# A change to a kernel

A Trainium2 kernel in raw Bass. Each change is traced through the code before it is run; then its result is given, and at the end why.

## The inputs

The reference program's inputs, by name, type and shape:

~~~text
L0_attn_x: float32 [8, 512, 128]
L0_attn_w_qkv: float32 [384, 128]
L0_attn_b_qkv: float32 [384]
L0_attn_w_out: float32 [128, 128]
L0_attn_b_out: float32 [128]
L0_ffn_w_gate: float32 [352, 128]
L0_ffn_w_up: float32 [352, 128]
L0_ffn_w_down: float32 [128, 352]
L1_attn_slope_rate: float32 [8, 1, 1]
L1_attn_qkvu_w: float32 [512, 128]
L1_attn_qkvu_b: float32 [512]
L1_attn_out_w: float32 [128, 128]
L1_attn_out_b: float32 [128]
L1_attn_theta: float32 [8, 1, 16]
L1_ffn_w_gate: float32 [352, 128]
L1_ffn_w_up: float32 [352, 128]
L1_ffn_w_down: float32 [128, 352]
L2_attn_Wq: float32 [128, 128]
L2_attn_Wk: float32 [128, 128]
L2_attn_Wv: float32 [128, 128]
L2_attn_Wo: float32 [128, 128]
L2_attn_pek: float32 [257, 8]
L2_attn_pev: float32 [257, 8]
L2_ffn_wqkv: float32 [2, 128, 1536]
L2_ffn_q_scale: float32 [2, 64]
L2_ffn_k_scale: float32 [2, 64]
L2_ffn_wo: float32 [2, 512, 128]
L2_ffn_ln_g: float32 [2, 128]
L2_ffn_ln_b: float32 [2, 128]
L2_ffn_w1: float32 [2, 128, 682]
L2_ffn_b1: float32 [2, 682]
L2_ffn_w2: float32 [2, 341, 128]
L2_ffn_b2: float32 [2, 128]
L3_attn_wq: float32 [128, 128]
L3_attn_bq: float32 [128]
L3_attn_wu: float32 [128, 128]
L3_attn_bu: float32 [128]
L3_ffn_router_w: float32 [8, 128]
L3_ffn_w1: float32 [8, 128, 512]
L3_ffn_w2: float32 [8, 512, 128]
~~~

## The kernel

This version passes the check below. Parts that the changes do not touch are left out, as marked.

~~~python
from contextlib import ExitStack
import numpy as np
import concourse.bass as bass
from concourse import mybir
F32 = mybir.dt.float32
BF16 = mybir.dt.bfloat16
I32 = mybir.dt.int32
U32 = mybir.dt.uint32
ALU = mybir.AluOpType
ACT = mybir.ActivationFunctionType
AX = mybir.AxisListType
P = 128
B, S, D = 8, 512, 128
NT = B * S // P
TB = S // P
# ... lines 16 to 20 left out
LQ = 64
# ... lines 22 to 36 left out
    def sb(self, name, shape, dt=F32):
        return self.stack.enter_context(self.nc.sbuf_tensor(f"{self.stage}_{name}", shape, dt))
    def ps(self, name, shape, dt=F32):
# ... lines 40 to 97 left out
        loaded = s.sem("loaded")
# ... lines 99 to 107 left out
        mean, var, t1, rstd = (s.sb(n, [P, NT]) for n in ("mean", "var", "t1", "rstd"))
        ring = s.sb("ring", [P, 2, TB, P])
        pt = s.ps("pt", [P, 2, TB * P])
        var_ready, sd_ready = s.sem("var_ready"), s.sem("sd_ready")
# ... lines 112 to 195 left out
        loaded = [s.sem("loaded0"), s.sem("loaded1")]
        turned, copied = s.sem("turned"), s.sem("copied")
# ... lines 198 to 219 left out
def softmax_heads(nc, stage, ident, qd3, kd3, out_d, mode, masks=None, extra=None, vall=None, skew=None):
# ... lines 221 to 224 left out
    with Scope(nc, stage) as s:
# ... lines 226 to 231 left out
        PTS = s.sb("PTS", [P, 2, 4, NPT, S])
# ... lines 233 to 242 left out
        scores_ready, max_ready, probs_ready = s.sem("scores_ready"), s.sem("max_ready"), s.sem("probs_ready")
        pt_ready, pt_by_dve, pt_by_act = s.sem("pt_ready"), s.sem("pt_by_dve"), s.sem("pt_by_act")
        v_read, v_ready, vr_ready = s.sem("v_read"), s.sem("v_ready"), s.sem("vr_ready")
        pv_done, o_copied = s.sem("pv_done"), s.sem("o_copied")
# ... lines 247 to 249 left out
            RS = s.sb("RS", [P, 4, TB, P])
            PB = s.sb("PB", [P, 2, TB, P])
# ... lines 252 to 608 left out
        normed, y_ready, added = s.sem("normed"), s.sem("y_ready"), s.sem("added")
# ... lines 610 to 672 left out
        v_ready, v_copied = s.sem("v_ready"), s.sem("v_copied")
# ... lines 674 to 743 left out
def turned_attention(nc, stage, X, qd3, kd3, od, rd, w, bias, ident_bf, full, scale=1.0, vall=None, fixed=None,
                     mask=None, sel=None):
    KA = KR6 + (4 if fixed is not None else 0)
    KX = KA + MROWS
    with Scope(nc, stage) as s:
        QS, KS = s.sb("QS", [P, 2, 8 * S], BF16), s.sb("KS", [P, 2, 8 * S], BF16)
        PTS = s.sb("PTS", [P, 2, 4, TB, S])
# ... lines 751 to 759 left out
        loaded = [s.sem("loaded0"), s.sem("loaded1")]
        k_loaded, k_grouped = [s.sem("k_loaded0"), s.sem("k_loaded1")], s.sem("k_grouped")
        fixed_loaded, init_done = s.sem("fixed_loaded"), s.sem("init_done")
        scores_ready, max_ready, hilo = s.sem("scores_ready"), s.sem("max_ready"), s.sem("hilo")
        mt_ready, mt_copied = s.sem("mt_ready"), s.sem("mt_copied")
        mt_loaded = [s.sem("mt_loaded0"), s.sem("mt_loaded1")]
        st_ready, probs_ready, pv_done, o_copied = s.sem("st_ready"), s.sem("probs_ready"), s.sem("pv_done"), s.sem("o_copied")
# ... lines 767 to 772 left out
        normed, y_ready, added = s.sem("normed"), s.sem("y_ready"), s.sem("added")
# ... lines 774 to 787 left out
        END = 32 * (B - 1) + 54
# ... lines 789 to 798 left out
        def freed(kind, k):
            return {"s": max_ready, "m": mt_copied, "v": vr_ready, "y": added}[kind], k + 1
# ... lines 801 to 950 left out
            def scores(a):
                T, i = a // 8, a % 8
                p, j = i // 4, i % 4
                b, g = T // 4, q_cols(T % 4, p)
                if a % 32 == 0:
                    pe.wait_ge(loaded[b % 2], 16 * 2 * (b // 2 + 1))
                    if full:
                        pe.wait_ge(k_grouped, b + 1)
                    else:
                        pe.wait_ge(k_loaded[b % 2], 16 * 2 * (b // 2 + 1))
                w = width(j)
                both = slot("s", a)
                for par in range(2):
                    out = both[:, par, :]
                    x, y = (KS, QS) if full else (QS, KS)
                    last = pe.matmul(out[:, 0:w], cols(x, KA, b % 2, par, g, j * P, P), cols(y, KA, b % 2, par, g, 0, w),
                                     start=True, stop=full, skip_group_check=True)
                    if mask is not None:
                        rows = slice(64 * par, 64 * par + 64)
                        for v in range(2):
                            last = pe.matmul(out[:, w - P:w], mask[1][rows, v, :], mask[0][rows, v, :], start=False, stop=(v == 1),
                                             skip_group_check=True)
                last.then_inc(scores_ready, 1)
            def attend(n):
                T, kb = n // 4, n % 4
                pe.wait_ge(probs_ready, 2 * (8 * T + 2 * kb + 2))
                if kb == 0:
                    pe.wait_ge(vr_ready, T + 1)
                    if T >= 1:
                        pe.wait_ge(o_copied, T)
                q0 = 0 if full else kb * P
                for h in range(4):
                    last = pe.matmul(o_ps[32 * h:32 * h + 32, q0:S], VR[:, T % 2, h, kb, :], PTS[:, T % 2, h, kb, q0:S],
                                     start=(kb == 0), stop=(kb == TB - 1), skip_group_check=True)
                last.then_inc(pv_done, 1)
# ... lines 986 to 1089 left out
def bcast(ap, n):
    return bass.AP(ap.tensor, ap.offset, [list(d) for d in ap.ap] + [[0, n]])
# ... lines 1092 to 1099 left out
    dve.tensor_reduce(sc, blocks(x), AX.X, ALU.max, apply_absolute_value=True)
# ... lines 1101 to 1125 left out
        loaded, rounded, turned, copied = s.sem("loaded"), s.sem("rounded"), s.sem("turned"), s.sem("copied")
# ... lines 1127 to 1166 left out
        ht_ready, hqt_ready, y_ready, y_added = (s.sem(n) for n in ("ht_ready", "hqt_ready", "y_ready", "y_added"))
# ... lines 1168 to 1236 left out
def newton_rstd(dve, rstd, var, t):
    dve.tensor_tensor(t, rstd, rstd, ALU.mult)
    dve.drain()
    dve.tensor_tensor(t, t, var, ALU.mult)
    dve.drain()
    dve.tensor_scalar(t, t, -0.5, 1.5, ALU.mult, ALU.add)
    dve.drain()
    return dve.tensor_tensor(rstd, rstd, t, ALU.mult)
def linear_attention(nc, stage, X, XNT, ident, c, slope, theta, bias, out_bias, WT, WO):
    with Scope(nc, stage) as s:
# ... lines 1247 to 1259 left out
        KT = s.sb("KT", [P, 2, TB, P])
# ... lines 1261 to 1263 left out
        OB, UO, UT, SQ = s.sb("OB", [P, TB * P]), s.sb("UO", [P, TB * P]), s.sb("UT", [P, TB * P]), s.sb("SQ", [P, P])
# ... lines 1265 to 1397 left out
        def _(pe):
            pe.wait_ge(tables_b, 1)
            pe.sem_inc(vu_ready, 1)
            def batch(i, u):
# ... lines 1402 to 1407 left out
                for j in range(TB):
                    dst = vu_ps[:, j // 2, (j % 2) * 256:(j % 2) * 256 + 256]
# ... lines 1410 to 1434 left out
                for g in range(2):
                    pe.wait_ge(ed_ready, HL * b + 4 * g + 4)
                    for j in range(TB):
                        c0 = j * P + g * 64
# ... lines 1439 to 1456 left out
def relative_tables(nc, stage, ident, pek, pev, skew_base, skew_d, rel_k, rel_v):
    with Scope(nc, stage) as s:
# ... lines 1459 to 1464 left out
        loaded, less_far, turned, split, stored, stacked = (
            s.sem(n) for n in ("loaded", "less_far", "turned", "split", "stored", "stacked"))
# ... lines 1467 to 1501 left out
NE, EF = 8, 512
# ... lines 1503 to 1507 left out
def route(nc, stage, XNT, routerT, c, COEF):
    with Scope(nc, stage) as s:
# ... lines 1510 to 1552 left out
        def _(dve):
            def step(ins):
# ... lines 1555 to 1567 left out
            for k, v in enumerate((v1, v2)):
# ... lines 1569 to 1572 left out
                dve.tensor_tensor(OHs[k][:], iota, bcast(idx[:], NE), ALU.is_equal).then_inc(onehot_ready, 1)
# ... lines 1574 to 1593 left out
def experts(nc, stage, X, XNT, COEF, W1, W2):
    NF = EF // P
    with Scope(nc, stage) as s:
# ... lines 1597 to 1601 left out
        def _(pe):
            def up(b, e):
                for f in range(NF):
# ... lines 1605 to 1607 left out
                    pe.matmul(h_ps[:, f, :], W1[:, e, f * P:(f + 1) * P], XNT[:, ds(b * S, S)], start=True, stop=True).then_inc(h_ready, 1)
# ... lines 1609 to 1628 left out
        def _(act):
            def batch(b):
                for e in range(NE):
# ... lines 1632 to 1634 left out
                    for f in range(NF):
                        act.wait_ge(h_ready, NF * n + f + 1)
                        act.activation(HT[:, e % 2, f, :], h_ps[:, f, :], ACT.Gelu).then_inc(h_gelu, 1)
# ... lines 1638 to 1641 left out
        def _(dve):
            cf = COEF[:].rearrange("p t e -> p (t e)")
            with dve.Fori(0, B) as b:
                for e in range(NE):
                    dve.wait_ge(y_ready, NE * b + e + 1)
                    for j in range(TB):
                        xs = X[:, ds(4 * b + j, 1), :].rearrange("p a f -> p (a f)")
                        last = dve.scalar_tensor_tensor(xs, y_ps[:, e % 2, j * P:(j + 1) * P], cf[:, ds((4 * b + j) * NE + e, 1)], xs,
                                                        ALU.mult, ALU.add)
                    last.then_inc(y_added, 1)
                    dve.drain()
LOCH = 8
LHID = 341
LINNER = LOCH * 64
# ... lines 1656 to 1668 stand in the diff
        V = s.sb("V", [P, 2, TB, 2, LINNER])
        NRM, RN, NT1 = s.sb("NRM", [P, TB, 2, LOCH]), s.sb("RN", [P, TB, 2, LOCH]), s.sb("NT1", [P, TB, 2, LOCH])
        QT, KT = s.sb("QT", [P, 4, S]), s.sb("KT", [P, 4, LQ + S])
# ... lines 1672 to 1686 stand in the diff
        def heads(a):
            return a.rearrange("p (h d) -> p h d", h=LOCH)
        def over_heads(a, lo, n):
            return bass.AP(a.tensor, a.offset + lo, [list(a.ap[0]), [0, LOCH], [1, n]])
        def at(t, d):
            v = (t - d) // PERIOD
            return v if (t - d) % PERIOD == 0 and 0 <= v < NV else None
# ... lines 1694 to 1723 stand in the diff
                for q in range(4):
                    for blk in range(2):
                        for par in range(2):
                            r = slice(64 * par, 64 * par + 64)
                            last = pe.matmul(both[64 * blk:64 * blk + 64, par, q * P:(q + 1) * P],
# ... lines 1729 to 1744 stand in the diff
                pe.wait_ge(m["pt_dve"], n + 1)
                for q in range(4):
                    for blk in range(2):
                        for par in range(2):
                            h = 2 * q + par
                            last = pe.matmul(out[64 * par:64 * par + 64, q * P + LQ * blk:q * P + LQ * blk + LQ],
# ... lines 1751 to 1827 stand in the diff
                    last.then_inc(m["yt_ready"], 1)
        @block.sync
        def _(sp):
            loads = []
            for n in range(2):
                loads += [(WQKV[:, n, :], w["wqkv"][n]), (WO[:, n], w["wo"][n].rearrange("(c p) f -> p c f", p=P)), (W1[:, n, :], w["w1"][n]),
                          (B2[:, n:n + 1], column(w["b2"][n])), (GB[:, n, 0:1], column(w["ln_g"][n])), (GB[:, n, 1:2], column(w["ln_b"][n]))]
                for k, (c0, r) in enumerate(LCHUNKS):
                    loads += [(W2[0:r, n, k, :], w["w2"][n][c0:c0 + r, :])]
                    for i in range(2):
                        loads += [(B1[0:r, n, i, k:k + 1], column(w["b1"][n][i * LHID + c0:i * LHID + c0 + r]))]
            for dst, src in loads:
                sp.dma_start(dst, src).then_inc(m["loaded"], 16)
            sp.wait_ge(m["loaded"], 16 * len(loads))
# ... lines 1842 to 1848 stand in the diff
                        sp.wait_ge(m["o_ready"], TB * (v - 1))
                    sp.dma_start(V[64:P, v % 2, :, 1, :], V[0:64, v % 2, :, 0, :]).then_inc(v_shifted[v % 2], 16)
                    sp.dma_start(V[0:64, v % 2, 1:TB, 1, :], V[64:P, v % 2, 0:TB - 1, 0, :]).then_inc(v_shifted[v % 2], 16)
        @block.gpsimd
        def _(pool):
            pool.memset(HT[:], 0.0)
            pool.memset(KT[:], 0.0)
# ... lines 1856 to 1861 stand in the diff
            for t in range(END):
                v = at(t, 0)
                if v is not None:
                    if v >= 1:
                        pool.wait_ge(m["q_ready"], 12 * v)
                    if v >= B:
                        pool.wait_ge(m["y_done"], v - B + 1)
                    y = stream(v)
                    pool.tensor_copy(HT[0:64, :], y[0:64, :])
# ... lines 1871 to 1891 stand in the diff
                        pool.wait_ge(m["ce_ready"], v)
# ... lines 1893 to 1926 stand in the diff
                            if v >= 1:
                                dve.wait_ge(m["qkt_ready"], 2 * (TB * (v - 1) + j) + i + 1)
                            dve.tensor_tensor(heads(QK[:, j, i, :]), heads(raw), over_heads(TAB[:, v // B, i, 0, j, :], 0, 64), ALU.mult)
                            if n >= 2:
                                dve.wait_ge(m["added"], n - 1)
                            for half in range(2):
                                o, r = 32 * half, 32 - 32 * half
# ... lines 1934 to 1995 stand in the diff
                        to = YT[:, v * S:(v + 1) * S]
                    else:
# ... lines 1998 to 2004 stand in the diff
                    dve.tensor_tensor(x, ps[:, where["x", v], :], x, ALU.add).then_inc(m["x_done"], 1)
            dve.drain()
        @block.scalar
# ... lines 2008 to 2016 stand in the diff
                        if n >= 2:
                            act.wait_ge(m["pt_ready"], n - 1)
                        for h in range(LOCH):
# ... lines 2020 to 2088 stand in the diff
    return v.rearrange("(p a) -> p a", a=1)
def row(v):
    return v.rearrange("(a p) -> a p", a=1)
def token_tiles(a):
    return a.rearrange("b (j p) f -> p (b j) f", p=P)
# ... lines 2094 to 2098 left out
def causal_attention(nc, X, XNT, ident, cst, scratch, i):
    with Scope(nc, "a0") as s:
        W, bias, rows = s.sb("W", [P, 4, P]), s.sb("bias", [P, 2]), s.sb("rows", [1, 2, P])
# ... lines 2102 to 2154 left out
        qd, kd, od, _ = scratch
# ... lines 2156 to 2190 left out
def reshaped_attention(nc, X, XNT, ident, cst, scratch, i):
    with Scope(nc, "a3") as s:
        W, bias = s.sb("W", [P, 2, P]), s.sb("bias", [P, 1])
# ... lines 2194 to 2207 left out
def expert_layer(nc, X, XNT, ident, cst, i):
    with Scope(nc, "f3") as s:
        W1, W2 = s.sb("W1", [P, NE, EF]), s.sb("W2", [P, NE, EF // P, P])
# ... lines 2211 to 2218 left out
def network(nc, i, cst, out):
    with Scope(nc, "net") as s:
        X, XN, XNT = s.sb("X", [P, NT, P]), s.sb("XN", [P, NT, P]), s.sb("XNT", [P, B * S])
        ident = s.sb("ident", [P, P])
        turned = (nc.dram_tensor("query_rows_d", (B, KR6, H * S), BF16).ap(),
                  nc.dram_tensor("key_rows_d", (B, KR6, H * S), BF16).ap(),
                  nc.dram_tensor("heads_d", (B, H, HD + 1, S), F32).ap(), nc.dram_tensor("inverse_sums_d", (B, H, S), F32).ap())
# ... lines 2226 to 2267 left out
~~~

## The check

Each version is built for the chip and then run in the instruction-level simulator with its race detector on. The run must end, and the outputs must be finite and agree with the reference within bounds. A version can fail by a data race, a semaphore race, a deadlock, NaN or inf, wrong values, a read of memory that it has not written, or a refusal by the build. The simulator fills memory that was never written with NaN and refuses most reads of bytes that still belong to an earlier tile.

## Change 1, to the kernel above

~~~diff
--- before.py
+++ after.py
@@ -1656,13 +1656,34 @@
 LCHUNKS = [(0, P), (P, P), (2 * P, LHID - 2 * P)]
 NV = 2 * B
 PERIOD = 16
+PROJECT, TURN, ATTEND = 1, 16, 18
+OUT = ATTEND + 6 + 4 * (TB - 1) + 1
+NORM = OUT + 3
+FEED = NORM + 7
+END = PERIOD * (NV - 1) + FEED + 7
+RSQRT = float(0x5F3759DF)
+def rsqrt_seed(dve, y, x):
+    dve.tensor_scalar(y.bitcast(I32), x.bitcast(I32), 1, None, ALU.logical_shift_right)
+    dve.drain()
+    return dve.tensor_scalar(y.bitcast(I32), y.bitcast(I32), -1.0, RSQRT, ALU.mult, ALU.add)
+def rsqrt_steps(eng, y, x, t):
+    for _ in range(3):
+        eng.tensor_tensor(t, y, y, ALU.mult)
+        eng.drain()
+        eng.tensor_tensor(t, t, x, ALU.mult)
+        eng.drain()
+        eng.tensor_scalar(t, t, -0.5, 1.5, ALU.mult, ALU.add)
+        eng.drain()
+        last = eng.tensor_tensor(y, y, t, ALU.mult)
+        eng.drain()
+    return last
 def local_network(nc, stage, X, XNT, YT, ident, c, w):
     with Scope(nc, stage) as s:
         WQKV, WO = s.sb("WQKV", [P, 2, 3 * LINNER]), s.sb("WO", [P, 2, 4, P])
         W1, W2 = s.sb("W1", [P, 2, 2 * LHID]), s.sb("W2", [P, 2, 3, P])
         B1, B2, GB = s.sb("B1", [P, 2, 2, 3]), s.sb("B2", [P, 2]), s.sb("GB", [P, 2, 2])
         TAB = c["TAB"]
-        mean_of = s.sb("mean_of", [P, P])
+        centre, ones, mean_of = s.sb("centre", [P, P]), s.sb("ones", [P, P]), s.sb("mean_of", [P, 1])
         HT = s.sb("HT", [P, S])
         SQ, T2 = s.sb("SQ", [P, 2, LINNER]), s.sb("T2", [P, 2, LINNER])
         QK = s.sb("QK", [P, TB, 2, LINNER])
@@ -1672,15 +1693,15 @@
         MX, SM = s.sb("MX", [P, 2, LOCH]), s.sb("SM", [P, 2, LOCH])
         PB, PT = s.sb("PB", [P, 2, LOCH, P]), s.sb("PT", [P, 2, LOCH, P])
         OT, Y2 = s.sb("OT", [P, 4, S]), s.sb("Y2", [P, S])
-        H2, CE, H2N = s.sb("H2", [P, S]), s.sb("CE", [P, S]), s.sb("H2N", [P, S])
-        VE, RS = s.sb("VE", [P, S]), s.sb("RS", [P, S])
-        GE, FH = s.sb("GE", [P, 2, S]), s.sb("FH", [P, 3, S])
+        H2, VE, H2N = s.sb("H2", [P, S]), s.sb("VE", [P, S]), s.sb("H2N", [P, S])
+        VAR, RS, TN, DIAG = s.sb("VAR", [P, TB]), s.sb("RS", [P, TB]), s.sb("TN", [P, TB]), s.sb("DIAG", [P, TB, P])
+        GE, FH = s.sb("GE", [P, 3, S]), s.sb("FH", [P, 3, S])
         ps = s.ps("ps", [P, 8, S])
-        names = ("loaded", "weights_in", "zeros_made", "ht_ready", "q_ready", "sq_ready", "v_copied", "turned", "reduced", "added",
-                 "nrm_ready", "sd_ready", "rn_ready", "qk_scaled", "qkt_ready", "qkt_copied", "s_ready", "max_ready", "probs_ready",
-                 "normed", "pt_ready", "pt_act", "pt_dve", "o_ready", "o_copied", "wo_ready", "y2_ready", "h2_ready", "mean_ready",
-                 "ce_ready", "cs_ready", "var_ready", "ve_ready", "fsd_ready", "hn_ready", "g_ready", "gelu_ready", "fh_ready",
-                 "f_ready", "y_done", "yt_ready", "x_done")
+        names = ("loaded", "weights_in", "zeros_made", "gain_in", "shift_ready", "shift_in", "ht_ready", "q_ready", "sq_ready", "v_copied",
+                 "turned", "reduced", "added", "seed_ready", "rn_ready", "qk_scaled", "qkt_ready", "qkt_copied", "s_ready", "max_ready",
+                 "probs_ready", "normed", "pt_ready", "pt_act", "pt_dve", "o_ready", "o_copied", "wo_ready", "y2_ready", "h2_ready",
+                 "ce_ready", "cs_ready", "var_ready", "vseed_ready", "diag_ready", "rs_ready", "rs_copied", "hn_ready", "gate_ready", "gelu_ready",
+                 "up_ready", "fh_ready", "f_ready", "y_done", "yt_ready", "x_done")
         m = {n: s.sem(n) for n in names}
         v_shifted = [s.sem("v_shifted0"), s.sem("v_shifted1")]
         block = s.block()
@@ -1694,30 +1715,28 @@
         def stream(v):
             cols = slice(v % B * S, (v % B + 1) * S)
             return XNT[:, cols] if v < B else YT[:, cols]
-        END = PERIOD * (NV - 1) + 52
-        where, holder, turn = {}, {}, [0]
+        where = {}
         def freed(kind, v, a=0, i=0):
             n = 2 * (TB * v + a) + i + 1
-            return {"q": ((m["turned"], n),), "v": ((m["v_copied"], TB * v + a + 1),), "t": ((m["qkt_copied"], n),),
-                    "s": ((m["probs_ready"], TB * v + a + 1),), "pa": ((m["pt_act"], TB * v + a + 1),),
-                    "pd": ((m["pt_dve"], TB * v + a + 1),), "o": ((m["o_copied"], TB * v + a + 1),), "w": ((m["y2_ready"], v + 1),),
-                    "mean": ((m["ce_ready"], v + 1),), "var": ((m["ve_ready"], v + 1),), "gate": ((m["gelu_ready"], 3 * v + a + 1),),
-                    "up": ((m["fh_ready"], 3 * v + a + 1),), "f": ((m["y_done"], v + 1),), "x": ((m["x_done"], v - B + 1),)}[kind]
+            return {"q": (m["turned"], n), "v": (m["v_copied"], TB * v + a + 1), "t": (m["qkt_copied"], n),
+                    "s": (m["probs_ready"], TB * v + a + 1), "pa": (m["pt_act"], TB * v + a + 1),
+                    "pd": (m["pt_dve"], TB * v + a + 1), "o": (m["o_copied"], TB * v + a + 1), "w": (m["y2_ready"], v + 1),
+                    "ce": (m["hn_ready"], v + 1), "var": (m["vseed_ready"], v + 1), "rs": (m["rs_copied"], v + 1),
+                    "gate": (m["gelu_ready"], 3 * v + a + 1), "up": (m["fh_ready"], 3 * v + a + 1),
+                    "f": (m["y_done"], v + 1), "x": (m["x_done"], v - B + 1)}[kind]
         @block.tensor
         def _(pe):
-            def take(n, *key):
-                if n == 2 and turn[0] % 2:
-                    turn[0] += 1
-                for k in range(n):
-                    bank = (turn[0] + k) % 8
-                    for sem, count in freed(*holder[bank]) if bank in holder else ():
-                        pe.wait_ge(sem, count)
-                    holder[bank] = key
-                where[key] = turn[0] % 8
-                turn[0] += n
-                return ps[:, where[key], :] if n == 1 else ps[:, where[key]:where[key] + 2, :]
-            def scores(v, j):
-                both = take(2, "s", v, j)
+            holder, until = {}, [0] * 8
+            def take(n, t, *key):
+                bank = min(range(0, 8, n), key=lambda k: max(until[k:k + n]))
+                for k in range(bank, bank + n):
+                    if k in holder:
+                        pe.wait_ge(*freed(*holder[k]))
+                    holder[k], until[k] = key, t
+                where[key] = bank
+                return ps[:, bank, :] if n == 1 else ps[:, bank:bank + 2, :]
+            def scores(v, j, t):
+                both = take(2, t + 1, "s", v, j)
                 pe.wait_ge(m["qkt_copied"], 2 * (TB * v + j) + 2)
                 for par in range(2):
                     pe.matmul(both[:, par, :], c["ident_bf"][:], c["band"][:, 1 if j == 0 else 0, :], start=True, stop=True)
@@ -1729,16 +1748,16 @@
                                              QT[r, q, j * P + LQ * blk:j * P + LQ * blk + LQ], KT[r, q, j * P + LQ * blk:j * P + LQ * blk + P],
                                              start=False, stop=True, skip_group_check=True)
                 last.then_inc(m["s_ready"], 1)
-            def turn_probs(v, j):
+            def turn_probs(v, j, t):
                 n = TB * v + j
-                halves = take(1, "pa", v, j), take(1, "pd", v, j)
+                halves = take(1, t + 1, "pa", v, j), take(1, t + 1, "pd", v, j)
                 pe.wait_ge(m["normed"], n + 1)
                 for h in range(LOCH):
                     last = pe.transpose(halves[h // 4][:, (h % 4) * P:(h % 4 + 1) * P], PB[:, j % 2, h, :], ident[:])
                 last.then_inc(m["pt_ready"], 1)
-            def attend(v, j):
+            def attend(v, j, t):
                 n = TB * v + j
-                out = take(1, "o", v, j)
+                out = take(1, t + 1, "o", v, j)
                 if j == 0:
                     pe.wait_ge(v_shifted[v % 2], 32 * (v // 2 + 1))
                 pe.wait_ge(m["pt_act"], n + 1)
@@ -1751,77 +1770,89 @@
                                              V[:, v % 2, j, 1 - blk, 64 * h:64 * h + 64], PT[:, j % 2, 4 * par + q, LQ * blk:LQ * blk + LQ],
                                              start=True, stop=True)
                 last.then_inc(m["o_ready"], 1)
-            def project(v, j, i):
-                out = take(1, "v", v, j) if i == 2 else take(1, "q", v, j, i)
+            def project(v, j, i, t):
+                out = take(1, t + 1, "v", v, j) if i == 2 else take(1, t + 1, "q", v, j, i)
                 if j == 0 and i == 0:
                     pe.wait_ge(m["ht_ready"], v + 1)
                 pe.matmul(out, HT[:, j * P:(j + 1) * P], WQKV[:, v // B, i * LINNER:(i + 1) * LINNER], start=True, stop=True).then_inc(m["q_ready"], 1)
-            def turn_qk(v, j, i):
-                out = take(1, "t", v, j, i)
+            def turn_qk(v, j, i, t):
+                out = take(1, t + 1, "t", v, j, i)
                 pe.wait_ge(m["qk_scaled"], 2 * (TB * v + j) + i + 1)
                 for q in range(4):
                     last = pe.transpose(out[:, q * P:(q + 1) * P], QK[:, j, i, q * P:(q + 1) * P], ident[:])
                 last.then_inc(m["qkt_ready"], 1)
             pe.wait_ge(m["weights_in"], 1)
             pe.wait_ge(m["zeros_made"], 1)
+            for n in range(2):
+                for i in range(2):
+                    for k, (c0, r) in enumerate(LCHUNKS):
+                        last = pe.matmul(ps[0:r, 0, 6 * n + 3 * i + k:6 * n + 3 * i + k + 1], W1[:, n, i * LHID + c0:i * LHID + c0 + r], GB[:, n, 1:2],
+                                         start=True, stop=True)
+            last.then_inc(m["shift_ready"], 1)
+            pe.wait_ge(m["gain_in"], 1)
             for t in range(END):
                 for j in range(TB):
-                    v = at(t, 17 + 4 * j)
+                    for i in range(3):
+                        v = at(t, PROJECT + 3 * j + i)
+                        if v is not None:
+                            project(v, j, i, t)
+                for j in range(TB):
+                    v = at(t, ATTEND + 4 * j)
                     if v is not None:
-                        scores(v, j)
-                    v = at(t, 20 + 4 * j)
+                        scores(v, j, t)
+                    v = at(t, ATTEND + 3 + 4 * j)
                     if v is not None:
-                        turn_probs(v, j)
-                    v = at(t, 21 + 4 * j)
+                        turn_probs(v, j, t)
+                    v = at(t, ATTEND + 5 + 4 * j)
                     if v is not None:
-                        attend(v, j)
+                        attend(v, j, t)
                 for j in range(TB):
-                    v = at(t, 1 + 2 * j)
+                    v = at(t, TURN + j)
                     if v is not None:
-                        project(v, j, 0)
-                        project(v, j, 1)
-                    v = at(t, 2 + 2 * j)
-                    if v is not None:
-                        project(v, j, 2)
-                    v = at(t, 13 + j)
-                    if v is not None:
-                        turn_qk(v, j, 0)
-                        turn_qk(v, j, 1)
-                v = at(t, 34)
+                        turn_qk(v, j, 0, t)
+                        turn_qk(v, j, 1, t)
+                v = at(t, OUT)
                 if v is not None:
-                    out = take(1, "w", v)
+                    out = take(1, t + 1, "w", v)
                     pe.wait_ge(m["o_copied"], TB * (v + 1))
                     for q in range(4):
                         last = pe.matmul(out, WO[:, v // B, q, :], OT[:, q, :], start=(q == 0), stop=(q == 3))
                     last.then_inc(m["wo_ready"], 1)
-                v = at(t, 36)
+                v = at(t, NORM)
                 if v is not None:
-                    out = take(1, "mean", v)
+                    out = take(1, t + 6, "ce", v)
                     pe.wait_ge(m["h2_ready"], v + 1)
-                    pe.matmul(out, mean_of[:], H2[:], start=True, stop=True).then_inc(m["mean_ready"], 1)
-                v = at(t, 38)
+                    pe.matmul(out, centre[:], H2[:], start=True, stop=True).then_inc(m["ce_ready"], 1)
+                v = at(t, NORM + 2)
                 if v is not None:
-                    out = take(1, "var", v)
+                    out = take(1, t + 1, "var", v)
                     pe.wait_ge(m["cs_ready"], v + 1)
-                    pe.matmul(out, mean_of[:], VE[:], start=True, stop=True).then_inc(m["var_ready"], 1)
-                v = at(t, 46)
+                    for j in range(TB):
+                        last = pe.matmul(out[:, j:j + 1], VE[:, j * P:(j + 1) * P], mean_of[:], start=True, stop=True)
+                    last.then_inc(m["var_ready"], 1)
+                v = at(t, NORM + 5)
                 if v is not None:
-                    pe.wait_ge(m["hn_ready"], v + 1)
-                    for k, (c0, n) in enumerate(LCHUNKS):
-                        for i, kind in enumerate(("gate", "up")):
-                            out = take(1, kind, v, k)
-                            pe.matmul(out[0:n], W1[:, v // B, (1 - i) * LHID + c0:(1 - i) * LHID + c0 + n], H2N[:],
-                                      start=True, stop=True).then_inc(m["g_ready"], 1)
-                v = at(t, 48)
+                    out = take(1, t + 1, "rs", v)
+                    pe.wait_ge(m["diag_ready"], v + 1)
+                    pe.matmul(out, ones[:], DIAG[:].rearrange("p j f -> p (j f)"), start=True, stop=True).then_inc(m["rs_ready"], 1)
+                for step, kind in ((FEED, "gate"), (FEED + 1, "up")):
+                    v = at(t, step)
+                    if v is not None:
+                        pe.wait_ge(m["hn_ready"], v + 1)
+                        for k, (c0, n) in enumerate(LCHUNKS):
+                            out = take(1, t + 1, kind, v, k)
+                            cols = (LHID if kind == "gate" else 0) + c0
+                            pe.matmul(out[0:n], W1[:, v // B, cols:cols + n], H2N[:], start=True, stop=True).then_inc(m[f"{kind}_ready"], 1)
+                v = at(t, FEED + 3)
                 if v is not None:
-                    out = take(1, "f", v)
+                    out = take(1, t + 1, "f", v)
                     pe.wait_ge(m["fh_ready"], 3 * (v + 1))
                     for k, (c0, n) in enumerate(LCHUNKS):
                         last = pe.matmul(out, W2[0:n, v // B, k, :], FH[0:n, k, :], start=(k == 0), stop=(k == 2))
                     last.then_inc(m["f_ready"], 1)
-                v = at(t, 50)
+                v = at(t, FEED + 5)
                 if v is not None and v >= B:
-                    out = take(1, "x", v)
+                    out = take(1, t + 1, "x", v)
                     pe.wait_ge(m["y_done"], v + 1)
                     for j in range(TB):
                         last = pe.transpose(out[:, j * P:(j + 1) * P], Y2[:, j * P:(j + 1) * P], ident[:])
@@ -1842,7 +1873,7 @@
             sp.sem_inc(m["weights_in"], 1)
             sp.wait_ge(m["zeros_made"], 1)
             for t in range(END):
-                v = at(t, 10)
+                v = at(t, PROJECT + 13)
                 if v is not None:
                     sp.wait_ge(m["v_copied"], TB * (v + 1))
                     if v >= 2:
@@ -1856,6 +1887,8 @@
             pool.memset(H2[:], 0.0)
             pool.memset(V[0:64, :, 0, 1, :], 0.0)
             pool.memset(mean_of[:], 1.0 / D)
+            pool.memset(ones[:], 1.0)
+            pool.tensor_scalar(centre[:], ident[:], -1.0 / D, None, ALU.add)
             pool.drain()
             pool.sem_inc(m["zeros_made"], 1)
             pool.drain()
@@ -1871,21 +1904,24 @@
                     pool.tensor_copy(HT[64:P, 1:S], y[64:P, 0:S - 1]).then_inc(m["ht_ready"], 1)
                     pool.drain()
                 for j in range(TB):
-                    v = at(t, 2 + 2 * j)
+                    for i in range(2):
+                        v = at(t, PROJECT + 3 * j + i + 2)
+                        if v is not None:
+                            pool.wait_ge(m["turned"], 2 * (TB * v + j) + i + 1)
+                            pool.tensor_tensor(QK[:, j, i, :], QK[:, j, i, :], T2[:, i, :], ALU.add).then_inc(m["added"], 1)
+                            pool.drain()
+                v = at(t, TURN - 2)
+                if v is not None:
+                    pool.wait_ge(m["seed_ready"], v + 1)
+                    rsqrt_steps(pool, RN[:], NRM[:], NT1[:]).then_inc(m["rn_ready"], 1)
+                for j in range(TB):
+                    v = at(t, TURN - 1 + j)
                     if v is not None:
                         for i in range(2):
-                            n = 2 * (TB * v + j) + i + 1
-                            pool.wait_ge(m["turned"], n)
-                            pool.tensor_tensor(QK[:, j, i, :], QK[:, j, i, :], T2[:, i, :], ALU.add).then_inc(m["added"], 1)
+                            last = pool.tensor_tensor(heads(QK[:, j, i, :]), heads(QK[:, j, i, :]), bcast(RN[:, j, i, :], 64), ALU.mult)
+                            last.then_inc(m["qk_scaled"], 1)
                             pool.drain()
-                    v = at(t, 12 + j)
-                    if v is not None:
-                        if j == 0:
-                            pool.wait_ge(m["rn_ready"], v + 1)
-                        for i in range(2):
-                            pool.tensor_tensor(heads(QK[:, j, i, :]), heads(QK[:, j, i, :]), bcast(RN[:, j, i, :], 64), ALU.mult).then_inc(m["qk_scaled"], 1)
-                            pool.drain()
-                v = at(t, 35)
+                v = at(t, NORM - 1)
                 if v is not None:
                     pool.wait_ge(m["y2_ready"], v + 1)
                     if v >= 1:
@@ -1893,34 +1929,29 @@
                     pool.tensor_copy(H2[0:64, :], Y2[0:64, :])
                     pool.tensor_copy(H2[64:P, 1:S], Y2[64:P, 0:S - 1]).then_inc(m["h2_ready"], 1)
                     pool.drain()
+                v = at(t, NORM + 4)
+                if v is not None:
+                    pool.wait_ge(m["vseed_ready"], v + 1)
+                    rsqrt_steps(pool, RS[:], VAR[:], TN[:])
+                    if v >= 1:
+                        pool.wait_ge(m["rs_ready"], v)
+                    each = bass.AP(ident[:].tensor, ident[:].offset, [list(ident[:].ap[0]), [0, TB], [1, P]])
+                    pool.tensor_tensor(DIAG[:], each, bcast(RS[:], P), ALU.mult).then_inc(m["diag_ready"], 1)
+                    pool.drain()
         @block.vector
         def _(dve):
             dve.wait_ge(m["weights_in"], 1)
+            dve.wait_ge(m["shift_ready"], 1)
+            dve.tensor_tensor(B1[:].rearrange("p n i k -> p (n i k)"), B1[:].rearrange("p n i k -> p (n i k)"), ps[:, 0, 0:12], ALU.add)
+            for n in range(2):
+                last = dve.tensor_scalar(W1[:, n, :], W1[:, n, :], GB[:, n, 0:1], None, ALU.mult)
+            dve.drain()
+            dve.sem_inc(m["gain_in"], 1)
             for t in range(END):
                 for j in range(TB):
-                    v = at(t, 17 + 4 * j)
-                    if v is not None:
-                        dve.wait_ge(m["s_ready"], TB * v + j + 1)
-                        bank = where["s", v, j]
-                        dve.tensor_reduce(MX[:, j % 2, :], ps[:, bank:bank + 2, :].rearrange("p a (h k) -> p (a h) k", h=4), AX.X, ALU.max,
-                                          negate=True).then_inc(m["max_ready"], 1)
-                    v = at(t, 19 + 4 * j)
-                    if v is not None:
-                        dve.wait_ge(m["probs_ready"], TB * v + j + 1)
-                        dve.reciprocal(SM[:, j % 2, :], SM[:, j % 2, :])
-                        dve.drain()
-                        dve.tensor_tensor(PB[:, j % 2, :, :], PB[:, j % 2, :, :], bcast(SM[:, j % 2, :], P), ALU.mult).then_inc(m["normed"], 1)
-                    v = at(t, 20 + 4 * j)
-                    if v is not None:
-                        n = TB * v + j
-                        dve.wait_ge(m["pt_ready"], n + 1)
-                        if n >= 2:
-                            dve.wait_ge(m["o_ready"], n - 1)
-                        dve.tensor_copy(PT[:, j % 2, 4:8, :], ps[:, where["pd", v, j], :].rearrange("p (q t) -> p q t", q=4)).then_inc(m["pt_dve"], 1)
-                for j in range(TB):
-                    v = at(t, 1 + 2 * j)
-                    if v is not None:
-                        for i in range(2):
+                    for i in range(2):
+                        v = at(t, PROJECT + 3 * j + i + 1)
+                        if v is not None:
                             n = 2 * (TB * v + j) + i
                             raw = ps[:, where["q", v, j, i], :]
                             dve.wait_ge(m["sq_ready"], n + 1)
@@ -1934,62 +1965,65 @@
                                 last = dve.tensor_tensor(heads(T2[:, i, :])[:, :, o:o + 32], heads(raw)[:, :, r:r + 32],
                                                          over_heads(TAB[:, v // B, i, 1, j, :], o, 32), ALU.mult)
                             last.then_inc(m["turned"], 1)
-                    v = at(t, 2 + 2 * j)
+                            if v >= 1 and n % (2 * TB) == 0:
+                                dve.wait_ge(m["rn_ready"], v)
+                            dve.tensor_reduce(NRM[:, j, i, :], heads(SQ[:, i, :]), AX.X, ALU.add).then_inc(m["reduced"], 1)
+                for j in range(TB):
+                    v = at(t, ATTEND + 2 + 4 * j)
                     if v is not None:
-                        for i in range(2):
-                            n = 2 * (TB * v + j) + i + 1
-                            dve.wait_ge(m["sq_ready"], n)
-                            dve.tensor_reduce(NRM[:, j, i, :], heads(SQ[:, i, :]), AX.X, ALU.add).then_inc(m["reduced"], 1)
-                v = at(t, 10)
+                        dve.wait_ge(m["probs_ready"], TB * v + j + 1)
+                        dve.reciprocal(SM[:, j % 2, :], SM[:, j % 2, :])
+                        dve.drain()
+                        dve.tensor_tensor(PB[:, j % 2, :, :], PB[:, j % 2, :, :], bcast(SM[:, j % 2, :], P), ALU.mult).then_inc(m["normed"], 1)
+                    v = at(t, ATTEND + 4 + 4 * j)
+                    if v is not None:
+                        n = TB * v + j
+                        dve.wait_ge(m["pt_ready"], n + 1)
+                        if n >= 2:
+                            dve.wait_ge(m["o_ready"], n - 1)
+                        dve.tensor_copy(PT[:, j % 2, 4:8, :], ps[:, where["pd", v, j], :].rearrange("p (q t) -> p q t", q=4)).then_inc(m["pt_dve"], 1)
+                    v = at(t, ATTEND + 4 * j)
+                    if v is not None:
+                        dve.wait_ge(m["s_ready"], TB * v + j + 1)
+                        bank = where["s", v, j]
+                        dve.tensor_reduce(MX[:, j % 2, :], ps[:, bank:bank + 2, :].rearrange("p a (h k) -> p (a h) k", h=4), AX.X, ALU.max,
+                                          negate=True).then_inc(m["max_ready"], 1)
+                v = at(t, TURN - 2)
                 if v is not None:
                     dve.drain()
-                    dve.tensor_scalar(NRM[:], NRM[:], 1e-24, None, ALU.max).then_inc(m["nrm_ready"], 1)
-                v = at(t, 11)
-                if v is not None:
-                    dve.wait_ge(m["sd_ready"], v + 1)
-                    dve.reciprocal(RN[:], RN[:])
+                    dve.tensor_scalar(NRM[:], NRM[:], 1e-24, None, ALU.max)
                     dve.drain()
-                    newton_rstd(dve, RN[:], NRM[:], NT1[:])
-                    dve.drain()
-                    dve.sem_inc(m["rn_ready"], 1)
-                v = at(t, 34)
+                    if v >= 1:
+                        dve.wait_ge(m["qk_scaled"], 2 * TB * v)
+                    rsqrt_seed(dve, RN[:], NRM[:]).then_inc(m["seed_ready"], 1)
+                v = at(t, OUT + 1)
                 if v is not None:
                     dve.wait_ge(m["wo_ready"], v + 1)
                     if v >= B + 1:
                         dve.wait_ge(m["yt_ready"], v - B)
                     dve.tensor_tensor(Y2[:], ps[:, where["w", v], :], stream(v), ALU.add).then_inc(m["y2_ready"], 1)
-                v = at(t, 36)
-                if v is not None:
-                    dve.wait_ge(m["mean_ready"], v + 1)
-                    dve.tensor_tensor(CE[:], H2[:], ps[:, where["mean", v], :], ALU.subtract).then_inc(m["ce_ready"], 1)
-                v = at(t, 38)
+                v = at(t, NORM + 3)
                 if v is not None:
                     dve.wait_ge(m["var_ready"], v + 1)
-                    dve.tensor_scalar(VE[:], ps[:, where["var", v], :], 1e-5, None, ALU.add).then_inc(m["ve_ready"], 1)
-                v = at(t, 43)
+                    if v >= 1:
+                        dve.wait_ge(m["diag_ready"], v)
+                    dve.tensor_scalar(VAR[:], ps[:, where["var", v], 0:TB], 1e-5, None, ALU.add)
+                    dve.drain()
+                    rsqrt_seed(dve, RS[:], VAR[:]).then_inc(m["vseed_ready"], 1)
+                v = at(t, NORM + 6)
                 if v is not None:
-                    dve.wait_ge(m["fsd_ready"], v + 1)
-                    dve.reciprocal(RS[:], RS[:])
-                    dve.drain()
-                v = at(t, 44)
-                if v is not None:
-                    newton_rstd(dve, RS[:], VE[:], GE[:, 0, :])
-                    dve.drain()
-                    dve.tensor_tensor(CE[:], CE[:], RS[:], ALU.mult)
-                    dve.drain()
-                    if v >= 1:
-                        dve.wait_ge(m["g_ready"], 6 * v)
-                    dve.tensor_scalar(H2N[:], CE[:], GB[:, v // B, 0:1], GB[:, v // B, 1:2], ALU.mult, ALU.add).then_inc(m["hn_ready"], 1)
-                v = at(t, 47)
+                    dve.wait_ge(m["rs_copied"], v + 1)
+                    dve.tensor_tensor(H2N[:], ps[:, where["ce", v], :], H2N[:], ALU.mult).then_inc(m["hn_ready"], 1)
+                v = at(t, FEED + 2)
                 if v is not None:
                     for k, (c0, n) in enumerate(LCHUNKS):
                         dve.wait_ge(m["gelu_ready"], 3 * v + k + 1)
-                        dve.wait_ge(m["g_ready"], 6 * v + 2 * k + 2)
+                        dve.wait_ge(m["up_ready"], 3 * v + k + 1)
                         if v >= 1 and k == 0:
                             dve.wait_ge(m["f_ready"], v)
-                        dve.scalar_tensor_tensor(FH[0:n, k, :], ps[0:n, where["up", v, k], :], B1[0:n, v // B, 0, k:k + 1], GE[0:n, k % 2, :],
+                        dve.scalar_tensor_tensor(FH[0:n, k, :], ps[0:n, where["up", v, k], :], B1[0:n, v // B, 0, k:k + 1], GE[0:n, k, :],
                                                  ALU.add, ALU.mult).then_inc(m["fh_ready"], 1)
-                v = at(t, 48)
+                v = at(t, FEED + 4)
                 if v is not None:
                     dve.wait_ge(m["f_ready"], v + 1)
                     if v < B:
@@ -1998,7 +2032,7 @@
                         dve.wait_ge(m["h2_ready"], v + 1)
                         to = Y2[:]
                     dve.scalar_tensor_tensor(to, ps[:, where["f", v], :], B2[:, v // B:v // B + 1], Y2[:], ALU.add, ALU.add).then_inc(m["y_done"], 1)
-                v = at(t, 50)
+                v = at(t, FEED + 6)
                 if v is not None and v >= B:
                     dve.wait_ge(m["yt_ready"], v - B + 1)
                     x = X[:, TB * (v - B):TB * (v - B + 1), :].rearrange("p j f -> p (j f)")
@@ -2008,9 +2042,52 @@
         def _(act):
             act.wait_ge(m["weights_in"], 1)
             act.wait_ge(m["zeros_made"], 1)
+            act.wait_ge(m["gain_in"], 1)
             for t in range(END):
                 for j in range(TB):
-                    v = at(t, 18 + 4 * j)
+                    for i in range(2):
+                        v = at(t, PROJECT + 3 * j + i + 1)
+                        if v is not None:
+                            n = 2 * (TB * v + j) + i
+                            act.wait_ge(m["q_ready"], 12 * v + 3 * j + i + 1)
+                            if n >= 2:
+                                act.wait_ge(m["reduced"], n - 1)
+                            act.activation(SQ[:, i, :], ps[:, where["q", v, j, i], :], ACT.Square).then_inc(m["sq_ready"], 1)
+                for j in range(TB):
+                    v = at(t, ATTEND + 4 + 4 * j)
+                    if v is not None:
+                        n = TB * v + j
+                        act.wait_ge(m["pt_ready"], n + 1)
+                        if n >= 2:
+                            act.wait_ge(m["o_ready"], n - 1)
+                        act.activation(PT[:, j % 2, 0:4, :], ps[:, where["pa", v, j], :].rearrange("p (q t) -> p q t", q=4), ACT.Copy).then_inc(m["pt_act"], 1)
+                    v = at(t, ATTEND + 6 + 4 * j)
+                    if v is not None:
+                        n = TB * v + j
+                        act.wait_ge(m["o_ready"], n + 1)
+                        if v >= 1 and j == 0:
+                            act.wait_ge(m["wo_ready"], v)
+                        act.activation(OT[:, :, j * P:(j + 1) * P], ps[:, where["o", v, j], :].rearrange("p (q t) -> p q t", q=4), ACT.Copy
+                                       ).then_inc(m["o_copied"], 1)
+                for j in range(TB):
+                    v = at(t, PROJECT + 3 * j + 3)
+                    if v is not None:
+                        act.wait_ge(m["q_ready"], 12 * v + 3 * j + 3)
+                        if v >= 2:
+                            act.wait_ge(m["o_ready"], TB * (v - 1))
+                            act.wait_ge(v_shifted[v % 2], 32 * (v // 2))
+                        act.activation(V[:, v % 2, j, 0, :], ps[:, where["v", v, j], :], ACT.Copy).then_inc(m["v_copied"], 1)
+                    v = at(t, TURN + 1 + j)
+                    if v is not None:
+                        for i in range(2):
+                            n = 2 * (TB * v + j) + i
+                            act.wait_ge(m["qkt_ready"], n + 1)
+                            if v >= 1:
+                                act.wait_ge(m["s_ready"], TB * (v - 1) + min(j + 1, TB - 1) + 1)
+                            dst = KT[:, :, LQ + j * P:LQ + (j + 1) * P] if i else QT[:, :, j * P:(j + 1) * P]
+                            act.activation(dst, ps[:, where["t", v, j, i], :].rearrange("p (q t) -> p q t", q=4), ACT.Copy).then_inc(m["qkt_copied"], 1)
+                for j in range(TB):
+                    v = at(t, ATTEND + 1 + 4 * j)
                     if v is not None:
                         n = TB * v + j
                         act.wait_ge(m["max_ready"], n + 1)
@@ -2020,69 +2097,25 @@
                             last = act.activation(PB[:, j % 2, h, :], ps[:, where["s", v, j] + h // 4, (h % 4) * P:(h % 4 + 1) * P],
                                                   ACT.Exp, bias=MX[:, j % 2, h:h + 1], accum_out=SM[:, j % 2, h:h + 1])
                         last.then_inc(m["probs_ready"], 1)
-                    v = at(t, 20 + 4 * j)
-                    if v is not None:
-                        n = TB * v + j
-                        act.wait_ge(m["pt_ready"], n + 1)
-                        if n >= 2:
-                            act.wait_ge(m["o_ready"], n - 1)
-                        act.activation(PT[:, j % 2, 0:4, :], ps[:, where["pa", v, j], :].rearrange("p (q t) -> p q t", q=4), ACT.Copy).then_inc(m["pt_act"], 1)
-                    v = at(t, 21 + 4 * j)
-                    if v is not None:
-                        n = TB * v + j
-                        act.wait_ge(m["o_ready"], n + 1)
-                        if v >= 1 and j == 0:
-                            act.wait_ge(m["wo_ready"], v)
-                        act.activation(OT[:, :, j * P:(j + 1) * P], ps[:, where["o", v, j], :].rearrange("p (q t) -> p q t", q=4), ACT.Copy
-                                       ).then_inc(m["o_copied"], 1)
-                for j in range(TB):
-                    v = at(t, 1 + 2 * j)
-                    if v is not None:
-                        for i in range(2):
-                            n = 2 * (TB * v + j) + i
-                            act.wait_ge(m["q_ready"], 12 * v + 3 * j + i + 1)
-                            if n >= 2:
-                                act.wait_ge(m["reduced"], n - 1)
-                            act.activation(SQ[:, i, :], ps[:, where["q", v, j, i], :], ACT.Square).then_inc(m["sq_ready"], 1)
-                    v = at(t, 2 + 2 * j)
-                    if v is not None:
-                        act.wait_ge(m["q_ready"], 12 * v + 3 * j + 3)
-                        if v >= 2:
-                            act.wait_ge(m["o_ready"], TB * (v - 1))
-                            act.wait_ge(v_shifted[v % 2], 32 * (v // 2))
-                        act.activation(V[:, v % 2, j, 0, :], ps[:, where["v", v, j], :], ACT.Copy).then_inc(m["v_copied"], 1)
-                    v = at(t, 13 + j)
-                    if v is not None:
-                        for i in range(2):
-                            n = 2 * (TB * v + j) + i
-                            act.wait_ge(m["qkt_ready"], n + 1)
-                            if v >= 1:
-                                act.wait_ge(m["s_ready"], TB * (v - 1) + min(j + 1, TB - 1) + 1)
-                            dst = KT[:, :, LQ + j * P:LQ + (j + 1) * P] if i else QT[:, :, j * P:(j + 1) * P]
-                            act.activation(dst, ps[:, where["t", v, j, i], :].rearrange("p (q t) -> p q t", q=4), ACT.Copy).then_inc(m["qkt_copied"], 1)
-                v = at(t, 11)
-                if v is not None:
-                    act.wait_ge(m["nrm_ready"], v + 1)
-                    if v >= 1:
-                        act.wait_ge(m["qk_scaled"], 2 * TB * v)
-                    act.activation(RN[:], NRM[:], ACT.Sqrt).then_inc(m["sd_ready"], 1)
-                v = at(t, 37)
+                v = at(t, NORM + 1)
                 if v is not None:
                     act.wait_ge(m["ce_ready"], v + 1)
-                    act.activation(VE[:], CE[:], ACT.Square).then_inc(m["cs_ready"], 1)
-                v = at(t, 43)
+                    if v >= 1:
+                        act.wait_ge(m["var_ready"], v)
+                    act.activation(VE[:], ps[:, where["ce", v], :], ACT.Square).then_inc(m["cs_ready"], 1)
+                v = at(t, NORM + 6)
                 if v is not None:
-                    act.wait_ge(m["ve_ready"], v + 1)
-                    act.activation(RS[:], VE[:], ACT.Sqrt).then_inc(m["fsd_ready"], 1)
-                v = at(t, 47)
+                    act.wait_ge(m["rs_ready"], v + 1)
+                    if v >= 1:
+                        act.wait_ge(m["up_ready"], 3 * v)
+                    act.activation(H2N[:], ps[:, where["rs", v], :], ACT.Copy).then_inc(m["rs_copied"], 1)
+                v = at(t, FEED + 1)
                 if v is not None:
+                    if v >= 1:
+                        act.wait_ge(m["fh_ready"], 3 * v)
                     for k, (c0, n) in enumerate(LCHUNKS):
-                        act.wait_ge(m["g_ready"], 6 * v + 2 * k + 1)
-                        if k == 2:
-                            act.wait_ge(m["fh_ready"], 3 * v + 1)
-                        elif v >= 1:
-                            act.wait_ge(m["fh_ready"], 3 * v)
-                        act.activation(GE[0:n, k % 2, :], ps[0:n, where["gate", v, k], :], ACT.Gelu, bias=B1[0:n, v // B, 1, k:k + 1]).then_inc(m["gelu_ready"], 1)
+                        act.wait_ge(m["gate_ready"], 3 * v + k + 1)
+                        act.activation(GE[0:n, k, :], ps[0:n, where["gate", v, k], :], ACT.Gelu, bias=B1[0:n, v // B, 1, k:k + 1]).then_inc(m["gelu_ready"], 1)
 CONSTANTS = ("ident", "causal", "alibi_q", "alibi_k", "band", "tril_incl", "ones", "tok_idx", "head_blocks", "quarter",
              "skew_base", "part_sum", "expert_idx", "mask_k", "mask_q", "sel", "rot_qc", "rot_qs", "rot_kc", "rot_ks")
 def column(v):
~~~

### Trace

1. Hunks in order.
- Constants: PROJECT=1, TURN=16, ATTEND=18, OUT=37, NORM=40, FEED=47, END=16·15+54=294; new `rsqrt_seed`, `rsqrt_steps`.
- Tiles: `centre`, `ones`, `mean_of` [P,1], VAR/RS/TN [P,4], DIAG [P,4,128], GE with 3 slots; CE is gone.
- Semaphore names: 45 plus two `v_shifted`.
- `freed` and `take`: a bank is picked by the least `until`; new kinds ce, rs.
- PE: 12 shift matmuls into bank 0 before the loop; new step times; ce, var, rs, gate, up matmuls.
- SP: the V shift moves to step 14.
- Pool: `ones`, `centre`; add at PROJECT+3j+i+2; `rsqrt_steps` on RN and RS; DIAG.
- DVE: a prologue adds `ps[:, 0, 0:12]` to B1 and scales W1; the loop is reordered; seeds.
- ACT: waits on `gain_in`; Sqrt removed; Square from PSUM; copy into H2N.

2. Shapes of the prologue. LCHUNKS = (0,128), (128,128), (256,85), since 341−256=85. The PE writes `ps[0:r, 0, 6*n+3*i+k : +1]`. Columns with k=0,1 (0,1,3,4,6,7,9,10) get 128 partitions. Columns with k=2 (2,5,8,11) get partitions 0..84 only. Each is a single start/stop matmul, so the bits cleared by a later start do not disturb data. B1 flattened as `(n i k)` has index 6n+3i+k, which matches.

3. Who writes what the DVE prologue reads? The line is `dve.tensor_tensor(B1[:]..., B1[:]..., ps[:, 0, 0:12], ALU.add)`, on all 128 partitions.
- B1 is loaded by `B1[0:r, n, i, k:k + 1]`, so B1[85:128, n, i, 2] is never loaded. The printed Pool memsets cover HT, KT, H2, V, `mean_of` and `ones`; none covers B1. In the old code B1 was read only as `B1[0:n, ...]`.
- `ps[85:128, 0, {2,5,8,11}]` is written by no instruction of this stage before the read. `ps` is allocated in this scope by `s.ps("ps", [P, 8, S])`. The PE's loop matmuls come after `pe.wait_ge(m["gain_in"], 1)`, which follows this read.
- Earlier stages, each in its own `Scope`, allocate PSUM and SBUF tiles too (`pt`, `o_ps`, `h_ps`, `vu_ps`). The position of this stage in `network` is in lines left out. The bytes are either never written or still belong to an earlier tile; under this tile's name they are unwritten in both cases.
So the first DVE compute instruction of the stage reads 43 partitions × 4 columns of unwritten bytes in two operands, on every schedule. The check lists such a read as a failure. The garbage lands only in B1[85:128,·,·,2], which later readers `B1[0:n, v // B, 0, k:k + 1]` and `B1[0:n, v // B, 1, k:k + 1]` skip, so no output is spoiled. The fault is the read itself.

4. Ordering of the prologue. The DVE waits `weights_in` and `shift_ready`. The latter sits on the last shift matmul, and the Trainium skill's "TensorE: Matmul & The Clock Gate" states that matmuls start and end in program order, so all W1 reads finish before the DVE scales W1 in place. `dve.drain()` then `sem_inc(gain_in)` orders bank 0 and W1 for the PE, and B1 for ACT. `centre` reads `ident` and is covered by the drain before `zeros_made`.

5. Operand legality. The shift matmul contracts over 128 partitions: lhsT [128,r], rhs [128,1]. The var matmul writes [128,1] from VE [128,128] and `mean_of` [128,1]. The rs matmul has N=512, one bank. Each DVE instruction has at most one PSUM tensor input. Pool touches only SBUF. `rsqrt_seed` uses a shift on I32 views, then mult/add on I32 through fp32; rounding past 2^24 costs only low seed bits, and three Newton steps follow. Whether the builder accepts these forms is not printed.

6. `rsqrt_steps(...).then_inc(m["rn_ready"], 1)` attaches the increment to the last multiply after a drain was issued. The scale on Pool reads RN after that drain. DVE overwrites NRM for v after `rn_ready ≥ v` (n%8==0), and overwrites RN after `qk_scaled ≥ 8v`. The scale of QK[j] follows Pool's own add, which waited `turned` and drained. For v=0: reduce at steps 2..12, add at 3..13, seed and steps at 14, scale at 15..18, turn at 16..19.

7. QK reuse. DVE writes QK[j,i] for v at 16v+2+3j+i, waiting `qkt_ready ≥ 2(4(v−1)+j)+i+1`, produced at 16(v−1)+16+j = 16v+j. j=0: 16v before 16v+2; j=3: 16v+3 before 16v+11. The producer always precedes.

8. PSUM banks. "q" is freed by `turned`; DVE reads it only after `sq_ready`, so ACT and DVE do not overlap on it. "s" is read by DVE (max) and then ACT after `max_ready`; freed by `probs_ready` at step +1. "ce" is read by ACT at 41; DVE reads it at 46 after `rs_copied` ← `rs_ready` ← `diag_ready` ← `vseed_ready` ← `var_ready` ← `cs_ready`, which orders the two. Is a bank ever taken before its release step? In local time u=t mod 16: project at 1..12, turn (2 banks) at 0..3, scores (2) at 2,6,10,14, turn_probs (2) at 5,9,13,1, attend at 7,11,15,3, w at 5, ce 8..14, var 10, rs 13, gate (3) 15, up (3) 0, f 2, x 4. Taken per step plus previous step: u0 5+4=9, u1 5+5=10, u2 6+5=11. Banks with `until = t` are reused in step t, which waits on consumers of step t that depend only on step t−1 PE work. At u0, 5 banks are needed, all free by `until ≤ 0`. At u2, 6 are needed of 8. No bank with `until > t` is forced, except possibly for the aligned pair; at u2, project takes one bank and three pairs remain. At u10, ce and project block at most two pairs. No cycle appears.

9. Norm chain. VE: ACT waits `var_ready ≥ v`. VAR/RS: DVE waits `diag_ready ≥ v`. DIAG: Pool waits `rs_ready ≥ v`. H2N: ACT waits `up_ready ≥ 3v`, after the gate matmuls in PE order. H2: Pool waits `ce_ready ≥ v`, now raised by the only reader. GE: ACT waits `fh_ready ≥ 3v`. With v=15, the last step is 240+53=293 < 294.

10. Arithmetic. centre = I − 1/D is symmetric, giving H2 minus the mean. var holds per-token means on partitions; ones·DIAG puts RS[f,j] in column j·128+f on all partitions. The shift uses unscaled W1 with beta, then W1 is scaled by gamma, which equals the old affine.

11. Weighing. Steps 4 to 10 close. Step 3 stands: the full-partition add reads B1[85:128] and bank 0 partitions 85..127 that nothing in this stage wrote, certain on every schedule and ahead of the loop. A builder refusal of the integer seed remains possible but is unsupported by printed lines. The forecast is a failure by a read of unwritten or stale memory; if the simulator only fills those bytes with NaN, a NaN report or a pass is the lesser alternative.

Verdict before the run: it reads memory that it has not written, or goes out of bounds (chance of passing: 17 in 100).

### Result

The version read memory that it had not written, or went out of bounds.

~~~text
RuntimeError: Attempt to read data for sbuf tensor f2_run_B1 (id: 128) accessed memory that's potentially conflicting with
  - a1_run_QF (line 38, 
~~~

## Trying a fix

Step 3 found this. `f2_run_B1` is its unloaded B1[85:128, ·, ·, 2], whose bytes the simulator still ascribes to `a1_run_QF`; the message is cut after "line 38,". A repair must limit both operands, B1 and bank 0, to each chunk's r partitions; filling them would only hide the read.

~~~diff
--- before.py
+++ after.py
@@ -1943,5 +1943,9 @@
             dve.wait_ge(m["weights_in"], 1)
             dve.wait_ge(m["shift_ready"], 1)
-            dve.tensor_tensor(B1[:].rearrange("p n i k -> p (n i k)"), B1[:].rearrange("p n i k -> p (n i k)"), ps[:, 0, 0:12], ALU.add)
+            for n in range(2):
+                for i in range(2):
+                    for k, (c0, r) in enumerate(LCHUNKS):
+                        col = 6 * n + 3 * i + k
+                        dve.tensor_tensor(B1[0:r, n, i, k:k + 1], B1[0:r, n, i, k:k + 1], ps[0:r, 0, col:col + 1], ALU.add)
             for n in range(2):
                 last = dve.tensor_scalar(W1[:, n, :], W1[:, n, :], GB[:, n, 0:1], None, ALU.mult)
~~~

Twelve adds with r = 128, 128 and 85 read only what the loads and shift matmuls wrote. They touch disjoint elements, need no drain between them, and stand before the existing drain and `gain_in`; no count changes. The remaining risk is a fault that the early stop hid: the integer seed, a race in the new norm chain, or a cycle through a bank taken by `scores` while the DVE waits on `s_ready`. Recounting the bank choices shows no such cycle, so a pass is favoured. Chance of passing: 77 in 100.

The patched version passed the check.

The run confirms that no read of unwritten or stale bytes is left and that no fault was hidden behind it in the simulator; the patched version was not run on a chip. The patch cures the fault: each add covers only its chunk's `0:r` in both operands. Every sum that is used stays, no wait is added, and one small instruction becomes twelve. The sentence before the patch that a repair must limit both operands, and that filling them would only hide the read, is too strict: fills of B1's short rows and of the same rows of bank 0, ordered before the loads, the shift matmuls and the add, would also make the bytes written ones.

## Why change 1 failed

The rule comes from the check: most reads of bytes that still belong to an earlier tile are refused, even where no output depends on them. Before the change every printed reader took `B1[0:n, ...]`, so the short chunk's unloaded rows were never read. The PSUM operand of the add had the same gap, which the message does not report. By the code only the checker objects, since the stale sums land in rows that later readers skip (on a chip: not run).

The trace in hindsight. Step 3 decided it, with the right cause. Step 1 is false in "45 plus two `v_shifted`": the tuple holds 46 names (10+10+10+10+6). Step 3 left open whether the bytes were unwritten or stale; the message settles it as stale for B1. Step 11's doubt between a refusal and a NaN fill is settled as a refusal. The printed part of the message does not report the PSUM read on partitions 85..127, the second operand in step 3, and the patched version no longer makes it. That version keeps the integer seed, the bank allocator and all waits, so the builder doubt of step 5 and the cycle check of step 8 close for the build and simulator. One premise of step 8 is false all the same: consumers of step t do not depend only on step t−1 PE work. At u6 the DVE's max waits for `s_ready` of scores issued in that same step, and only after it does the DVE raise `y2_ready`, which frees the "w" bank. The run that passed, not this argument, shows that no deadlock follows.

To carry over. When a change adds a whole-tile operation (`[:]`) on a tile filled chunk by chunk, compare its partition range with each load's or matmul's `0:r`; a short last chunk leaves rows unwritten, in an SBUF or a PSUM operand alike, unless something else fills them first.
